# A change to a kernel

A Trainium2 kernel in raw Bass. Each change is traced through the code before it is run; then its result is given, and at the end why.

## The inputs

From the reference program:

~~~python
kernel_name = 'mk_decoder_preln_d1_seqx_r8_9d40ed'
~~~

The reference program's inputs, by name, type and shape:

~~~text
x: float32 [4, 512, 128]
ctx_1024: float32 [4, 77, 128]
L0_attn_w_norm_in: float32 [128]
L0_attn_conv_w: float32 [128, 4]
L0_attn_conv_b: float32 [128]
L0_attn_wq: float32 [128, 512]
L0_attn_wk: float32 [128, 512]
L0_attn_wv: float32 [128, 1024]
L0_attn_w_out: float32 [1024, 128]
L0_attn_w_spike: float32 [128, 512]
L0_attn_w_au: float32 [128, 64]
L0_attn_b_au: float32 [64]
L0_attn_w_ad: float32 [64, 512]
L0_attn_b_ad: float32 [512]
L0_attn_alpha_spike: float32 [1, 8, 64]
L0_attn_w_beta: float32 [128, 8]
L0_attn_b_beta: float32 [8]
L0_attn_beta_spike: float32 [1, 8, 64]
L0_attn_w_hn: float32 [8, 128]
L0_attn_w_u1: float32 [128, 64]
L0_attn_b_u1: float32 [64]
L0_attn_w_u2: float32 [64, 128]
L0_attn_b_u2: float32 [128]
L0_attn_w_ffn: float32 [128]
L0_attn_w_ff1: float32 [128, 512]
L0_attn_w_ff3: float32 [128, 512]
L0_attn_w_ff2: float32 [512, 128]
L0_xattn_Wq: float32 [128, 1024]
L0_xattn_bq: float32 [1024]
L0_xattn_Wk: float32 [128, 1024]
L0_xattn_bk: float32 [1024]
L0_xattn_Wv: float32 [128, 1024]
L0_xattn_bv: float32 [1024]
L0_xattn_Wo: float32 [1024, 128]
L0_xattn_bo: float32 [128]
L0_xattn_ln_gamma: float32 [128]
L0_xattn_ln_beta: float32 [128]
L0_ffn_k0: bool [256, 512]
L0_ffn_k1: bool [512, 512]
L0_ffn_k2: bool [512, 128]
L0_ffn_s0: float32 []
L0_ffn_s1: float32 []
L0_ffn_s2: float32 []
~~~

## The kernel

This version passes the check below. Parts that the changes do not touch are left out, as marked.

~~~python
from contextlib import ExitStack
import concourse.bass as bass
from concourse import mybir
P = 128
F32 = mybir.dt.float32
U32 = mybir.dt.uint32
U8 = mybir.dt.uint8
ACT = mybir.ActivationFunctionType
ALU = mybir.AluOpType
AX = mybir.AxisListType
VEC = {}
_at = 0
for _name, _n in (("conv_w", 4), ("conv_b", 1), ("w_norm", 1), ("b_ad", 4), ("alpha_spike", 4),
                  ("beta_spike", 4), ("b_au", 1), ("b_u1", 1), ("b_u2", 1), ("w_hn", 8), ("w_ffn", 1),
                  ("b_beta", 4), ("bq", 8), ("bk", 8), ("bv", 8), ("bo", 1), ("ln_gamma", 1),
                  ("ln_beta", 1), ("s0", 1), ("s1", 1), ("s2", 1)):
    VEC[_name] = (_at, _n)
    _at += _n
NVEC = _at
def decoder_kernel(nc, x, ctx_in, vec_in, wq, wk, w_spike, wv, w_out, w_au, w_ad, w_beta, w_u1, w_u2,
                   w_ff1, w_ff3, w_ff2, Wq, Wk, Wv, Wo, k0, k1, k2, out):
    B, T, D = x.shape
    TOK = B * T
    NT = TOK // P
    DK, DV = 64, 128
    HP = wq.shape[1] // P
    C = 64
    NC = T // C
    LEVELS = 6
    R = w_au.shape[1]
    FT = w_ff1.shape[1] // P
    XP = Wq.shape[1] // P
    XH = 2 * XP
    S = ctx_in.shape[1]
    CTX = B * S
    assert D == P and 2 * DK == P and DV == P and T == 512 and HP == 4 and XP == 8
    ctx = ExitStack()
    with ctx:
        def sb(name, shape, dt=F32):
# ... lines 40 to 46 stand in the diff
        aT, bT = gates[:, 0], gates[:, 1]
        zT = sb("zT", [P, TOK])
        hT = sb("hT", [P, TOK])
        wv_sb = sb("wv_sb", [P, HP, 2, DV])
        wu1_sb = sb("wu1_sb", [P, R])
        wu2_sb = sb("wu2_sb", [R, D])
        ident = sb("ident", [P, P])
        bdones = sb("bdones", [P, P])
        mean_w = sb("mean_w", [P, P])
        mask = sb("mask", [P, LEVELS, P])
        vec = sb("vec", [P, NVEC])
        WORK = 13800
        work = sb("work", [P, WORK])
        used = [0]
        def region(shape, of=work, cursor=used):
            n = 1
            for s in shape:
                n *= s
            flat = of[:, cursor[0]:cursor[0] + n]
            cursor[0] += n
            assert cursor[0] <= of.shape[1], cursor
            names = "abcd"[:len(shape)]
            if len(shape) == 1:
                return flat
            sizes = {c: s for c, s in zip(names[1:], shape[1:])}
            return flat.rearrange(f"p ({' '.join(names)}) -> p {' '.join(names)}", **sizes)
        def v(name, i=0, rows=P):
            return vec[0:rows, VEC[name][0] + i:VEC[name][0] + i + 1]
        primed = [sem("au_ok"), sem("sq_ok"), sem("ss_mm"), sem("bc_ok"), sem("qk_ok"), sem("nrm_inv"),
# ... lines 76 to 101 left out
        half = sb("half", [P, NT])
# ... lines 103 to 114 left out
        with nc.Block() as block:
            @block.sync
            def _(sp):
# ... lines 118 to 120 left out
                for dst, src in ((wsp_sb, w_spike.rearrange("d (a n) -> d a n", a=HP)),
# ... lines 122 to 125 left out
                                 (wv_sb[:, :, :, :], wv.rearrange("d (a b n) -> d a b n", a=HP, b=2)),
                                 (wu1_sb[:, :], w_u1), (wu2_sb[:, :], w_u2)):
                    sp.dma_start(dst, src).then_inc(w_loaded, 16)
            @block.gpsimd
            def _(gp):
                for s in primed:
                    gp.sem_inc(s, 1)
                gp.memset(half[:, :], -0.5).then_inc(consts, 1)
                gp.memset(h0T[:, :, 0:PAD], 0.0).then_inc(consts, 1)
                gp.memset(mean_w[:, :], 1.0 / D).then_inc(consts, 1)
                gp.memset(ident[:, :], 0.0).then_inc(consts, 1)
# ... lines 137 to 139 left out
                gp.affine_select(out=ident[:, :], in_=ident[:, :], compare_op=ALU.not_equal, fill=1.0,
# ... lines 141 to 147 left out
                keep_block(bdones[:, :].rearrange("p (a t) -> p a t", a=2), C, 2, C, C, 7)
                done = 9
                for l in range(LEVELS):
                    L = 1 << l
                    late = mask[:, l, :].rearrange("p (j s t) -> p j s t", s=2, t=L)[:, :, 1, :]
                    gp.memset(late, 1.0).then_inc(consts, 1)
                    gp.wait_ge(consts, done + 1)
                    keep_block(late, 2 * L, P // (2 * L), L, L, done + 1)
                    done += 3
                for i, (src, dst) in enumerate(((1, 2), (3, 4))):
                    gp.wait_ge(vn, (4, 8)[i])
                    gp.tensor_tensor(mom[:, dst, :], mom[:, src, :], half[:, :], ALU.pow).then_inc(pn, 1)
            N_CONST = 9 + 3 * LEVELS
            @block.vector
            def _(ve):
                ve.wait_ge(x_loaded, 16)
                ve.tensor_reduce(mom[:, 0, :], xn, AX.X, ALU.add).then_inc(vn, 1)
# ... lines 165 to 170 left out
                ve.tensor_reduce(mom[:, 0, :], sqn, AX.X, ALU.add).then_inc(setup, 1)
                ve.wait_ge(setup, 1)
                ve.tensor_scalar(mom[:, 1, :], mom[:, 0, :], 1.0 / D, 1e-5, ALU.mult, ALU.add).then_inc(vn, 1)
# ... lines 174 to 179 left out
                ve.tensor_reduce(mom[:, 0, :], sqn, AX.X, ALU.add).then_inc(vn, 1)
                ve.wait_ge(vn, 7)
                ve.tensor_scalar(mom[:, 3, :], mom[:, 0, :], 1.0 / D, 1e-6, ALU.mult, ALU.add).then_inc(vn, 1)
# ... lines 183 to 187 left out
                for b in range(B):
                    ve.tensor_scalar(conv[:, b], h0T[:, b, 0:T], v("conv_w", 0), v("conv_b"), ALU.mult, ALU.add)\
                        .then_inc(conv_ok, 1)
                for j in range(1, PAD + 1):
                    for b in range(B):
                        ve.wait_ge(conv_ok, B * (j - 1) + b + 1)
                        ve.scalar_tensor_tensor(conv[:, b], h0T[:, b, j:j + T], v("conv_w", j), conv[:, b],
                                                ALU.mult, ALU.add).then_inc(conv_ok, 1)
                for b in range(B):
                    ve.wait_ge(sig_ok, b + 1)
                    ve.tensor_tensor(hT[:, b * T:(b + 1) * T], conv[:, b], sig[:, b], ALU.mult).then_inc(h_ok, 1)
# ... lines 199 to 204 left out
            def _(ac):
                ac.wait_ge(vn, 3)
                ac.activation(sqn, zn, ACT.Square).then_inc(an, 1)
                for n in range(NT // 4):
                    ac.wait_ge(tr_mm, n + 1)
                    ac.copy(zT[:, n * 512:(n + 1) * 512], bank[n][:, :])
# ... lines 211 to 219 left out
            def _(pe):
                pe.wait_ge(consts, N_CONST)
                pe.wait_ge(x_loaded, 16)
                for k, (src, ready) in enumerate(((zn, 5), (hn, 9))):
                    pe.wait_ge(vn, ready)
                    for n in range(NT // 4):
                        for j in range(4):
                            last = pe.transpose(bank[4 * k + n][:, j * P:(j + 1) * P],
                                                src[:, 4 * n + j, :], ident[:, :])
# ... lines 229 to 231 left out
        with nc.Block() as block:
            @block.tensor
            def _(pe):
                for n in range(B * HP):
# ... lines 236 to 238 left out
                    pe.matmul(bank[n % len(bank)][:, :], wsp_sb[:, hp, :], hT[:, b * T:(b + 1) * T],
# ... lines 240 to 268 left out
        def qk_dst(j, tok):
            return (qT if j < HP else kT)[:, j % HP, tok]
        with nc.Block() as block:
            @block.vector
            def _(ve):
                ve.memset(neg_mem, 0.0).then_inc(fired, 1)
                with ve.Fori(0, B) as b:
                    def window(w):
                        done = (2 * b + w) * STEPS
                        ve.wait_ge(win_in, 2 * b + w + 1)
                        for j in range(STEPS):
                            now = win[:, w, :, j]
                            ve.wait_ge(fired, done + j + 1)
                            ve.scalar_tensor_tensor(now, neg_mem, -0.9, now, ALU.mult, ALU.add).then_inc(charged, 1)
# ... lines 283 to 287 left out
                    ve.scalar_tensor_tensor(auT[:, bass.ds(b * T, T)], bank[7][0:R, :], v("b_au", 0, R), au_sig,
                                            ALU.add, ALU.mult).then_inc(au_ok, 1)
                    ve.wait_ge(nrm_ok, b + 1)
                    ve.tensor_scalar(nrm_e, nrm, 1e-6, None, ALU.add).then_inc(nrm_add, 1)
# ... lines 292 to 295 left out
            def _(pe):
                pe.wait_ge(mconst, 6)
                with pe.Fori(0, B) as b:
                    tok = bass.ds(b * T, T)
                    pe.wait_ge(au_ok, at(b))
                    pe.matmul(bank[7][0:R, :], wau_sb[:, :], hT[:, tok], start=True, stop=True).then_inc(au_mm, 1)
# ... lines 302 to 305 left out
                    for j in range(NQK):
                        pe.wait_ge(sq_ok, at(b * NQK + j - 3)) if j >= 4 else pe.wait_ge(sq_ok, at(b * NQK))
                        pe.matmul(bank[j % 4][:, :], (wq_sb if j < HP else wk_sb)[:, j % HP, :], hT[:, tok],
# ... lines 309 to 318 left out
            def _(ac):
                with ac.Fori(0, B) as b:
                    tok = bass.ds(b * T, T)
                    ac.wait_ge(au_mm, b + 1)
                    ac.activation(au_sig, bank[7][0:R, :], ACT.Sigmoid, bias=v("b_au", 0, R)).then_inc(au_sg, 1)
                    for j in range(NQK):
                        ac.wait_ge(qk_mm, b * NQK + j + 1)
                        ac.copy(qk_dst(j, tok), bank[j % 4][:, :]).then_inc(raw_ok, 1)
                        ac.wait_ge(ss_mm, at(b * NQK + j - 1)) if j >= 2 else ac.wait_ge(ss_mm, at(b * NQK))
                        ac.activation(sq_buf[:, j % 2, :], bank[j % 4][:, :], ACT.Square).then_inc(sq_ok, 1)
# ... lines 329 to 331 left out
                    for j in range(NQK):
                        ac.wait_ge(bc_mm, b * NQK + j + 1)
                        ac.wait_ge(qk_ok, at(b * NQK + j - 1)) if j >= 2 else ac.wait_ge(qk_ok, at(b * NQK))
                        ac.copy(inv_bc[:, j % 2, :], bank[5 + j % 2][:, :]).then_inc(bc_ok, 1)
            @block.gpsimd
            def _(gp):
# ... lines 338 to 344 left out
                for par in range(2):
                    gp.wait_ge(mconst, 3 + par)
                    for j in range(NQK):
                        last = gp.tensor_copy(pick[:, j, 2 * j + par:2 * j + par + 1], bdones[:, C * par:C * par + 1])
# ... lines 349 to 352 left out
                with gp.Fori(0, B) as b:
                    tok = bass.ds(b * T, T)
# ... lines 355 to 363 left out
                    for j in range(NQK):
                        gp.wait_ge(bc_ok, at(b * NQK + j + 1))
                        gp.tensor_tensor(qk_dst(j, tok), qk_dst(j, tok), inv_bc[:, j % 2, :], ALU.mult)\
# ... lines 367 to 380 left out
        with nc.Block() as block:
            @block.tensor
            def _(pe):
                with pe.Fori(0, B) as b:
                    tok = bass.ds(b * T, T)
                    for g in range(NG):
                        n, s = b * NG + g, g % 2
                        pe.wait_ge(beta_ok, at(n - 1)) if g else pe.wait_ge(beta_ok, at(n))
                        pe.matmul(bank[4 * s + 2][:, :], wbeta_rep[:, g].rearrange("p a b -> p (a b)"),
                                  hT[:, tok], start=True, stop=False)
                        pe.matmul(bank[4 * s][:, :], wad_sb[:, g, :], auT[:, tok], start=True, stop=True)\
# ... lines 392 to 398 left out
            def _(ve):
                ve.tensor_scalar(spk[:, 0, :], aT[:, 0, 0:T], 1.0, None, ALU.is_gt).then_inc(spk_ok, 1)
                with ve.Fori(0, B) as b:
                    tok = bass.ds(b * T, T)
                    for g in range(NG):
                        n, s = b * NG + g, g % 2
                        g1, tok1 = (g + 1, tok) if g + 1 < NG else (0, bass.ds((b + 1) % B * T, T))
# ... lines 406 to 410 left out
                        ve.scalar_tensor_tensor(zal[:, s, :], spk[:, s, :], v("alpha_spike", g), bank[4 * s][:, :],
                                                ALU.mult, ALU.add).then_inc(zal_ok, 1)
                        ve.wait_ge(cnt_mm, n + 1)
                        ve.wait_ge(al0_ok, at(n + 1))
                        ve.scalar_tensor_tensor(aT[:, g, tok], bank[4 * s + 1][:, :], 0.0, al0[:, s, :],
                                                ALU.is_equal, ALU.max).then_inc(alpha_ok, 1)
                        ve.wait_ge(be0_ok, n + 1)
                        ve.scalar_tensor_tensor(bT[:, g, tok], bank[4 * s + 1][:, :], 0.0, be0[:, s, :],
                                                ALU.is_gt, ALU.mult).then_inc(beta_ok, 1)
            @block.scalar
            def _(ac):
                with ac.Fori(0, B) as b:
                    for g in range(NG):
                        n, s = b * NG + g, g % 2
                        ac.wait_ge(zal_ok, n + 1)
                        ac.wait_ge(beta_ok, at(n - 1)) if g >= 2 else ac.wait_ge(beta_ok, at(b * NG))
                        ac.activation(al0[:, s, :], zal[:, s, :], ACT.Sigmoid, bias=v("b_ad", g)).then_inc(al0_ok, 1)
                        ac.wait_ge(beta_mm, at(n + 1))
                        ac.activation(be0[:, s, :], bank[4 * s + 2][:, :], ACT.Sigmoid, bias=v("b_beta", g))\
                            .then_inc(be0_ok, 1)
        used[0] = 0
        W = C // 2
        state = region([B, HP, DV])
        KS = region([2, HP, C])
        KQ = region([3, 2, HP, C])
        AQ = region([3, HP, C])
        E = region([2, LEVELS, HP, C])
        X = region([HP, C])
        XT = region([2, HP, C])
        Z = region([LEVELS, HP, C])
        KSn = region([2, HP, C])
        res = region([HP, DV])
        U = region([HP, DV])
        On = region([HP, DV])
        osq = region([HP, DV])
        decay = region([B, HP])
        tot_of = [None] + [region([2, HP, C >> l]) for l in range(1, LEVELS)]
# ... lines 448 to 455 stand in the diff
        keys_ok = sem("keys_ok")
        ks_ok = sem("ks_ok")
        tot_ok = sem("tot_ok")
        dec_ok = sem("dec_ok")
        lvl_mm = sem("lvl_mm")
        aq_ok = sem("aq_ok")
        e_ok = sem("e_ok")
        x_init = sem("x_init")
        x0_mm, x0_ok = sem("x0_mm"), sem("x0_ok")
        z_mm, z_ok = sem("z_mm"), sem("z_ok")
        x_mm, x_ok = sem("x_mm"), sem("x_ok")
        xt_mm, xt_ok = sem("xt_mm"), sem("xt_ok")
        ksn_mm, ksn_ok = sem("ksn_mm"), sem("ksn_ok")
        res_mm, res_ok = sem("res_mm"), sem("res_ok")
        u_mm, u_ok = sem("u_mm"), sem("u_ok")
        o_mm, o_sq = sem("o_mm"), sem("o_sq")
        ms_ok, rr_ok, on_ok = sem("ms_ok"), sem("rr_ok"), sem("on_ok")
        s_mm, s_ok = sem("s_mm"), sem("s_ok")
        yout_mm, yout_ok = sem("yout_mm"), sem("yout_ok")
        ROUNDS = NC * B
        NKQ = LEVELS + 1
        NKS = LEVELS
        NTOT = LEVELS - 1
        NINV = LEVELS - 1
        NX = NINV - 1
        NZERO = 5
        NFOLD = LEVELS + 1
        head_rows = [slice(C * par, C * par + C) for par in range(2)]
        def first_half(t, l):
            return t.rearrange("p a (j s t) -> p a j s t", s=2, t=1 << l)[:, :, :, 0, :]
        def second_half(t, l):
            return t.rearrange("p a (j s t) -> p a j s t", s=2, t=1 << l)[:, :, :, 1, :]
# ... lines 488 to 497 stand in the diff
                self.it, self.b = it, it % B
                self.tok = slice(self.b * T + c * C, self.b * T + c * C + C)
                self.two, self.three = it % 2, it % 3
        def rounds(body):
            def at_round(i):
                return Round(i) if 0 <= i < ROUNDS else None
            for i in range(-3, ROUNDS + 1):
                body(*[at_round(i + k) for k in (-1, 0, 1, 2, 3)])
        with nc.Block() as block:
            @block.gpsimd
            def _(gp):
                for t in (state, E, Z):
                    gp.memset(t, 0.0).then_inc(zeroed, 1)
                gp.memset(ms[:, 2, :], -0.5).then_inc(zeroed, 1)
                gp.memset(ms[:, 3, :], 1e-6).then_inc(zeroed, 1)
                gp.wait_ge(zeroed, NZERO)
                def keys(n):
                    if n.it >= 2:
                        gp.wait_ge(ksn_mm, n.it - 1)
                    gp.tensor_tensor(KS[:, n.two], kT[:, :, n.tok], bT[:, :, n.tok], ALU.mult).then_inc(keys_ok, 1)
                def products(n):
                    if n.it:
                        gp.wait_ge(kq_ok, n.it * NKQ)
                    a = aT[:, :, n.tok].rearrange("p a (j s) -> p a j s", s=2)
                    gp.tensor_tensor(tot_of[1], a[:, :, :, 0].unsqueeze(1).broadcast_to([P, 2, HP, W]),
                                     a[:, :, :, 1].unsqueeze(1).broadcast_to([P, 2, HP, W]), ALU.mult)\
                        .then_inc(tot_ok, 1)
                    for l in range(1, NTOT):
# ... lines 526 to 530 left out
                    gp.tensor_tensor(decay[:, n.b, :], tot_of[NTOT][:, 0, :, 0], tot_of[NTOT][:, 0, :, 1],
                                     ALU.mult).then_inc(dec_ok, 1)
                def suffix(n, l):
                    first = first_half(KS[:, n.two], l)
                    if l == 0:
                        by = aT[:, :, n.tok].rearrange("p a (j s) -> p a j s", s=2)[:, :, :, 1:2]
                    else:
                        by = tot_of[l][:, 0].rearrange("p a (j s) -> p a j s", s=2)[:, :, :, 1:2]\
                            .broadcast_to([P, HP, W >> l, 1 << l])
                    gp.wait_ge(lvl_mm, n.it * LEVELS + l + 1)
# ... lines 541 to 545 left out
                def root(n):
                    gp.wait_ge(o_sq, n.it + 1)
                    gp.tensor_tensor(ms[:, 0, :], ms[:, 0, :], ms[:, 3, :], ALU.add).then_inc(ms_ok, 1)
                    gp.wait_ge(ms_ok, n.it + 1)
                    gp.tensor_tensor(ms[:, 1, :], ms[:, 0, :], ms[:, 2, :], ALU.pow).then_inc(rr_ok, 1)
                def body(prev, cur, nxt, aft, aft2):
                    if prev:
                        root(prev)
# ... lines 554 to 566 left out
            def _(ve):
                for l in range(LEVELS):
                    halves = mask[:, l, :].rearrange("p (x j s t) -> p x j s t", x=2, s=2, t=1 << l)[:, :, :, 1, :]
                    ve.tensor_tensor(late_mask[:, l].rearrange("p (j t) -> p j t", t=1 << l), halves[:, 0], halves[:, 1],
                                     ALU.add).then_inc(folded, 1)
                ve.tensor_tensor(eye, ident[:, 0:C], ident[:, C:2 * C], ALU.add).then_inc(folded, 1)
                ve.wait_ge(zeroed, NZERO)
                ve.wait_ge(folded, NFOLD)
                def prefixes(n):
                    if n.it >= 3:
                        ve.wait_ge(s_mm, n.it - 2)
                    ve.scalar_tensor_tensor(KQ[:, n.three, 0], kT[:, :, n.tok], -1.0, aT[:, :, n.tok],
                                            ALU.mult, ALU.mult)
                    ve.tensor_tensor(KQ[:, n.three, 1], qT[:, :, n.tok], aT[:, :, n.tok], ALU.mult).then_inc(kq_ok, 1)
                def prefix(n, l):
                    ve.wait_ge(lvl_mm, n.it * LEVELS + l + 1)
                    ve.wait_ge(kq_ok, n.it * NKQ + l + 1)
                    if l == 0:
                        second = KQ[:, n.three].rearrange("p x a (j s) -> p x a j s", s=2)[:, :, :, :, 1]
                        by = aT[:, :, n.tok].rearrange("p a (j s) -> p a j s", s=2)[:, :, :, 0].unsqueeze(1)\
                            .broadcast_to([P, 2, HP, W])
                    else:
                        second = second_half(KQ[:, n.three].rearrange("p x a t -> p (x a) t"), l)
                        by = tot_of[l].rearrange("p x a (j s) -> p (x a) j s", s=2)[:, :, :, 0:1]\
                            .broadcast_to([P, 2 * HP, W >> l, 1 << l])
                        ve.wait_ge(tot_ok, n.it * NTOT + l)
                    ve.tensor_tensor(second, second, by, ALU.mult).then_inc(kq_ok, 1)
                def diagonal(n):
                    ve.tensor_tensor(AQ[:, n.three], diag_out, eye.unsqueeze(1).broadcast_to([P, HP, C]), ALU.mult)\
                        .then_inc(aq_ok, 1)
                    ve.wait_ge(aq_ok, n.it + 1)
                def keep(n, l):
                    mk = late_mask[:, l].rearrange("p (j t) -> p j t", t=1 << l).unsqueeze(1)\
                        .broadcast_to([P, HP, W >> l, 1 << l])
                    ps = level_out(l)
                    ve.tensor_tensor(second_half(E[:, n.two, l], l), ps[:, :, 0], mk, ALU.mult)
                    if l:
                        ve.wait_ge(e_ok, n.it * LEVELS + l)
                    ve.copy_predicated(second_half(AQ[:, n.three], l), mk.bitcast(U32), ps[:, :, 1]).then_inc(e_ok, 1)
                def start_x(n):
                    ve.wait_ge(e_ok, n.it * LEVELS + 1)
                    if n.it >= 2:
                        ve.wait_ge(u_mm, n.it - 1)
                    ve.tensor_tensor(XT[:, n.two], E[:, n.two, 0], eye.unsqueeze(1).broadcast_to([P, HP, C]), ALU.add)\
                        .then_inc(x_init, 1)
# ... lines 612 to 618 stand in the diff
                    ve.tensor_tensor(at_, at_, packed(psXT, l), ALU.add).then_inc(xt_ok, 1)
                def update(n):
                    ve.wait_ge(dec_ok, n.it + 1)
# ... lines 622 to 634 stand in the diff
                        if l == NINV:
                            if aft:
                                start_x(aft)
                            if aft2:
                                prefixes(aft2)
                        if nxt and l < NINV:
                            add_x(nxt, l)
                        if nxt:
                            add_xt(nxt, l)
                        if aft:
                            prefix(aft, l)
                            keep(aft, l)
                        if prev and l == 2:
                            normalise(prev)
                        if cur and l == 4:
                            update(cur)
                    if aft2:
                        prefix(aft2, 0)
                        diagonal(aft2)
                        keep(aft2, 0)
                rounds(body)
            @block.tensor
            def _(pe):
                pe.wait_ge(zeroed, NZERO)
                pe.wait_ge(folded, NFOLD)
                def level(n, l):
                    pe.wait_ge(kq_ok, n.it * NKQ + l + 1)
                    if l == 0:
# ... lines 663 to 680 stand in the diff
                    pe.wait_ge(x_ok, n.it * NX)
                    for hp in range(HP):
                        for rows in head_rows:
                            last = pe.matmul(x0_out[rows, hp], XT[rows, n.two, hp], eye[rows], start=True, stop=True)
# ... lines 685 to 694 stand in the diff
                    if l == 1:
                        pe.wait_ge(x0_ok, n.it + 1)
                    else:
# ... lines 698 to 704 stand in the diff
                    pe.wait_ge(z_ok, n.it * NINV + l)
                    if l >= 2:
# ... lines 707 to 718 stand in the diff
                    for hp in range(HP):
                        for rows in head_rows:
                            last = pe.matmul(packed(psXT, l)[rows, hp], Z[rows, l, hp],
                                             second_half(XT[:, n.two], l)[rows, hp], start=True, stop=True)
# ... lines 723 to 776 stand in the diff
                        if nxt:
                            make_z(nxt, l)
                        if cur:
                            if l == 1:
                                values(cur)
                            if l == 2:
                                correct(cur)
                            if l == 3:
# ... lines 785 to 803 stand in the diff
                        level(aft2, 0)
                    if aft:
                        turn_ks(aft)
                rounds(body)
            @block.scalar
            def _(ac):
# ... lines 810 to 816 stand in the diff
                def keep_ks(n):
                    ac.wait_ge(ksn_mm, n.it + 1)
# ... lines 819 to 840 stand in the diff
                        if nxt:
                            copy_z(nxt, l)
                        if cur and l == 2:
# ... lines 844 to 851 stand in the diff
                        copy_start(aft)
                        keep_ks(aft)
                rounds(body)
        late = gates[:, :, :, :].rearrange("p g a t -> p (g a t)")
        late_at, used[0] = [0], 0
        def late_region(shape):
            return region(shape, late, late_at)
        wff1_sb = late_region([FT * P])
        wff3_sb = late_region([FT * P])
        wff2_sb = late_region([FT, D])
        Wq_sb = late_region([XP, P])
        Wk_sb = late_region([XP, P])
        Wv_sb = late_region([XP * P])
        Wo_sb = late_region([XP, D])
        N0 = k0.shape[1]
        F2 = N0 // P
        w0_sb = late_region([2, N0])
        w1_sb = late_region([F2, k1.shape[1]])
        w2_sb = late_region([F2, D])
        k0_sb = late_region([2 * N0 // 4]).bitcast(U8).rearrange("p (a n) -> p a n", a=2)
        k1_sb = late_region([F2 * k1.shape[1] // 4]).bitcast(U8).rearrange("p (a n) -> p a n", a=F2)
        k2_sb = late_region([F2 * D // 4]).bitcast(U8).rearrange("p (a n) -> p a n", a=F2)
        NTB = T // P
        Q2 = late_region([XP, T])
        XO = Q2
        wout_sb = region([2 * HP, D])
        ctx_sb = region([B, D])[0:S]
        ctxT = region([B, S])
# ... lines 880 to 884 left out
        FH = hT[:, :].rearrange("p (f t) -> p f t", f=FT)
# ... lines 886 to 919 left out
        with nc.Block() as block:
            @block.sync
            def _(sp):
                sp.dma_start(ctx_sb, ctx_in.rearrange("b s d -> s b d")).then_inc(ctx_ld, 16)
                sp.dma_start(wout_sb, w_out.rearrange("(h v) d -> v h d", v=DV)).then_inc(wout_ld, 16)
                for dst, src in ((wff1_sb, w_ff1), (wff3_sb, w_ff3),
# ... lines 926 to 932 left out
                    sp.dma_start(dst, src).then_inc(tw, 16)
# ... lines 934 to 945 left out
            def _(gp):
                gp.memset(KB, 0.0).then_inc(kb_zero, 1)
                gp.wait_ge(tw, TW_SIGN)
                gp.tensor_scalar(w0_sb, k0_sb, 2.0, -1.0, ALU.mult, ALU.add).then_inc(signs, 1)
                gp.tensor_scalar(w1_sb, k1_sb, 2.0, -1.0, ALU.mult, ALU.add).then_inc(signs, 1)
                gp.tensor_scalar(w2_sb, k2_sb, 2.0, -1.0, ALU.mult, ALU.add).then_inc(signs, 1)
# ... lines 952 to 955 left out
                gp.tensor_tensor(centre_w, ident[:, :], mean_w[:, :], ALU.subtract).then_inc(signs, 1)
                def root(b, k):
                    gp.wait_ge(n_eps, b * NORMS + k + 1)
                    gp.tensor_tensor(stat[:, 1], stat[:, 0], half[:, 0:NTB], ALU.pow).then_inc(n_rs, 1)
# ... lines 960 to 971 left out
            def _(pe):
                pe.wait_ge(ctx_ld, 16)
                for j in range(B):
                    last = pe.transpose(bank[0][:, j * S:(j + 1) * S], ctx_sb[:, j, :], ident[0:S, 0:S])
# ... lines 976 to 986 left out
                def spread_root(b, k):
                    pe.wait_ge(n_rs, b * NORMS + k + 1)
                    for n in range(NTB):
                        last = pe.matmul(bank[3][:, n * P:(n + 1) * P], stat[:, 1, n:n + 1].broadcast_to([P, P]),
                                         ident[:, :], start=True, stop=True)
                    last.then_inc(n_bc, 1)
                def front_u1(tok):
                    pe.matmul(bank[1][0:R, :], wu1_sb[:, :], zT[:, tok], start=True, stop=True).then_inc(u1_mm, 1)
                def front_out(tok, heads):
                    for h in heads:
                        last = pe.matmul(bank[0][:, :], wout_sb[:, h, :], (qT, kT)[h % 2][:, h // 2, tok],
# ... lines 998 to 1008 left out
                with pe.Fori(0, B) as b:
# ... lines 1010 to 1014 left out
                    for f in range(FT):
                        if f >= 2:
                            pe.wait_ge(ff_ok, b * FT + f - 1)
                        for j, w in enumerate((wff1_sb, wff3_sb)):
# ... lines 1019 to 1021 left out
                    for f in range(FT):
                        pe.wait_ge(ff_ok, b * FT + f + 1)
                        pe.matmul(bank[0][:, :], wff2_sb[:, f, :], FH[:, f, :], start=f == 0, stop=False,
                                  skip_group_check=True)
                    pe.wait_ge(x_in, b * 16 + 16)
                    for n in range(NTB):
                        last = pe.matmul(bank[0][:, n * P:(n + 1) * P], x_nat[:, n, :], ident[:, :],
                                         start=False, stop=True, skip_group_check=True)
# ... lines 1030 to 1052 left out
                    def scores(n):
                        pe.wait_ge(sub_ok, at(b * 3 * NTB + 3 * n))
                        for j, (a0, na) in enumerate(NP3):
# ... lines 1056 to 1062 left out
                    for n in range(NTB):
                        i = b * NTB + n
                        pe.wait_ge(pr_ok, i + 1)
                        for q in range(4):
# ... lines 1067 to 1071 left out
                            for h in range(4):
                                last = pe.transpose(bank[q % 3][0:S, h * P:(h + 1) * P], PR[:, n % 2, 4 * q + h, :], ident[:, :])
# ... lines 1074 to 1079 left out
                        for h in range(XH):
                            a, par = h // 2, h % 2
                            last = pe.matmul((bank[3], bank[7])[a // 4][DK * par:DK * par + DK, (a % 4) * P:(a % 4 + 1) * P],
# ... lines 1083 to 1121 left out
                    for n in range(NTB):
                        last = pe.transpose(bank[5][:, n * P:(n + 1) * P], m[5][:, n * P:(n + 1) * P], ident[:, :])
                    last.then_inc(yt2_mm, 1)
            @block.scalar
            def _(ac):
                ac.wait_ge(ctx_mm, 1)
                ac.copy(ctxT, bank[0][:, 0:B * S].rearrange("p (b s) -> p b s", b=B)).then_inc(ctx_ok, 1)
                def square(src):
                    ac.activation(m[1], src, ACT.Square).then_inc(n_sq, 1)
# ... lines 1131 to 1143 left out
                with ac.Fori(0, B) as b:
# ... lines 1145 to 1153 left out
                    ac.copy(m[0], bank[2][:, :]).then_inc(cen_out, 1)
                    ac.wait_ge(kb_mm, b + 1)
                    for j in range(2):
                        for par in range(2):
                            rows = slice(DK * par, DK * par + DK)
                            for a in range(4):
                                last = ac.activation(KB[rows, 4 * j + a, par, :],
                                                     bank[j][rows, a * S:(a + 1) * S], ACT.Identity,
                                                     bias=vec[rows, VEC["bk"][0] + 4 * j + a:VEC["bk"][0] + 4 * j + a + 1])
                            last.then_inc(kb_ok, 1)
                    ac.copy(cb, ctxT[:, bass.ds(b, 1), :].squeeze(1)).then_inc(cb_ok, 1)
# ... lines 1165 to 1168 left out
                    for j in range(2):
                        ac.copy(VB[:, j * 512:(j + 1) * 512], bank[2 + j][0:S, :]).then_inc(vb_ok, 1)
# ... lines 1171 to 1173 left out
                    def keep_turned(n, q):
# ... lines 1175 to 1177 left out
                        ac.copy(PT[:, 4 * q:4 * q + 4, :], bank[q % 3][0:S, :].rearrange("p (h t) -> p h t", h=4))\
# ... lines 1179 to 1199 left out
                    ac.copy(m[0], bank[2][:, :]).then_inc(cen_out, 1)
# ... lines 1201 to 1203 left out
                    ac.copy(m[0], bank[2][:, :]).then_inc(cen_out, 1)
# ... lines 1205 to 1214 left out
                    ac.copy(m[6], bank[5][:, :]).then_inc(row_done, 1)
            @block.vector
            def _(ve):
                def factors(b, k):
                    ve.wait_ge(n_mm, b * NORMS + k + 1)
                    ve.tensor_scalar(stat[:, 0], bank[3][:, 0:NTB], EPS[k], None, ALU.add).then_inc(n_eps, 1)
# ... lines 1221 to 1227 left out
                def front_act(row):
                    ve.wait_ge(u1_sig, row + 1)
                    ve.scalar_tensor_tensor(u1_act, bank[1][0:R, :], v("b_u1", 0, R), u1_gate,
                                            ALU.add, ALU.mult).then_inc(u1_ok, 1)
# ... lines 1232 to 1235 left out
                def front_y1(row, tok):
                    ve.wait_ge(gated, row + 1)
                    ve.tensor_tensor(m[3], m[2], zT[:, tok], ALU.add).then_inc(y1_ok, 1)
# ... lines 1239 to 1241 left out
                with ve.Fori(0, B) as b:
# ... lines 1243 to 1251 left out
                    ve.tensor_tensor(m[4], m[3], bank[0][:, :], ALU.add).then_inc(x1_ok, 1)
                    factors(b, 1)
                    ve.tensor_tensor(m[3], m[0], bank[3][:, :], ALU.mult).then_inc(n_out, 1)
                    def less_max(n):
                        i = b * NTB + n
                        ve.wait_ge(pt_mm, at(i * 4 - 4)) if n >= 2 else ve.wait_ge(pt_mm, at(b * NTB * 4))
                        for j, (a0, na) in enumerate(NP3):
# ... lines 1259 to 1261 left out
                            ve.tensor_reduce(smx[:, n % 2, 0, heads], ps, AX.X, ALU.max).then_inc(mx_ok, 1)
# ... lines 1263 to 1266 left out
                    def inverse_sum(n):
                        i = b * NTB + n
                        ve.wait_ge(exp_ok, i + 1)
                        ve.tensor_reduce(smx[:, n % 2, 1, :], PR[:, n % 2], AX.X, ALU.add).then_inc(sum_ok, 1)
# ... lines 1271 to 1288 left out
                    ve.scalar_tensor_tensor(m[5], bank[0][:, :], v("bo"), m[3], ALU.add, ALU.add).then_inc(wo_ok, 1)
# ... lines 1290 to 1293 left out
                    ve.scalar_tensor_tensor(m[4], m[3], v("ln_beta"), m[4], ALU.add, ALU.add).then_inc(x2_ok, 1)
# ... lines 1295 to 1301 left out
                    ve.scalar_tensor_tensor(m[5], bank[4][:, :], v("s2"), m[4], ALU.mult, ALU.add).then_inc(y_ok, 1)
_OUT = "out_dram"
def pack_vectors(a, np):
    rows = {
# ... lines 1306 to 1319 left out
    packed = np.zeros((P, NVEC), np.float32)
    for name, (at, n) in VEC.items():
        r = rows[name]
        packed[:r.shape[0], at:at + n] = r
    return packed
def kernel(**inputs):
# ... lines 1326 to 1329 left out
    arrays = {"x": a["x"], "ctx": a["ctx_1024"], "vec": pack_vectors(a, np)}
# ... lines 1331 to 1344 left out
~~~

## The check

Each version is built for the chip and then run in the instruction-level simulator with its race detector on. The run must end, and the outputs must be finite and agree with the reference within bounds. A version can fail by a data race, a semaphore race, a deadlock, NaN or inf, wrong values, a read of memory that it has not written, or a refusal by the build. The simulator fills memory that was never written with NaN and refuses most reads of bytes that still belong to an earlier tile.

## Change 1, to the kernel above

~~~diff
--- before.py
+++ after.py
@@ -40,7 +40,8 @@
             return ctx.enter_context(nc.sbuf_tensor(name, shape, dt))
         def sem(name):
             return ctx.enter_context(nc.semaphore(name))
-        bank = [ctx.enter_context(nc.psum_tensor(f"bank{i}", [P, 512], F32)) for i in range(8)]
+        banks = ctx.enter_context(nc.psum_tensor("banks", [P, 8 * 512], F32))
+        bank = [banks[:, 512 * i:512 * i + 512] for i in range(8)]
         qT = sb("qT", [P, HP, TOK])
         kT = sb("kT", [P, HP, TOK])
         gates = sb("gates", [P, 2, HP, TOK])
@@ -448,8 +449,13 @@
         late_mask = region([LEVELS, W])
         eye = region([C])
         ms = mom[:, 0:4, 0:HP]
-        psL = bank[0:2]
-        psZ, psX, psXT, psR, psO, psT = bank[2:8]
+        def paired(k):
+            return banks[:, k * 512:(k + 2) * 512].rearrange("p (a n) -> p a n", a=HP)
+        psL, psR, psOT = paired(0), paired(2), paired(4)
+        psZX, psXT = bank[6], bank[7]
+        diag_out, level_at = psL[:, :, 0:C], psL[:, :, C:2 * C]
+        value_out, ksn_out = psR[:, :, 0:DV], psR[:, :, DV:DV + C]
+        o_out, turned = psOT[:, :, 0:DV], psOT[:, :, DV:2 * DV]
         zeroed = sem("zeroed")
         folded = sem("folded")
         kq_ok = sem("kq_ok")
@@ -488,10 +494,13 @@
         def packed(ps, l):
             return ps[:, 0:HP * W].rearrange("p (a j t) -> p a j t", a=HP, t=1 << l)
         def level_out(l):
-            return psL[l % 2][:, 0:2 * HP * W].rearrange("p (a x j t) -> p a x j t", a=HP, x=2, t=1 << l)
-        diag_out = psL[0][:, HP * C:2 * HP * C].rearrange("p (a t) -> p a t", a=HP)
-        whole = [t[:, 0:HP * C].rearrange("p (a t) -> p a t", a=HP) for t in (psX, psXT)]
-        x0_out, ksn_out = whole
+            return level_at.rearrange("p a (x j t) -> p a x j t", x=2, t=1 << l)
+        x0_out = psZX[:, 0:HP * C].rearrange("p (a t) -> p a t", a=HP)
+        crossed = [(par, 2 * ((par + swap) % 2) + s) for s in range(2) for swap in range(2) for par in range(2)]
+        def from_head(par, hp):
+            return head_rows[par], hp
+        def to_time(par, hp):
+            return head_rows[hp // 2], 2 * par + hp % 2
         class Round:
             def __init__(self, it):
                 c = it // B
@@ -612,7 +621,7 @@
                 def add_x(n, l):
                     ve.wait_ge(x_mm, n.it * NX + l)
                     at_ = first_half(X, l)
-                    ve.tensor_tensor(at_, at_, packed(psX, l), ALU.add).then_inc(x_ok, 1)
+                    ve.tensor_tensor(at_, at_, packed(psZX, l), ALU.add).then_inc(x_ok, 1)
                 def add_xt(n, l):
                     ve.wait_ge(xt_mm, n.it * NINV + l)
                     at_ = second_half(XT[:, n.two], l)
@@ -622,13 +631,13 @@
                     ve.wait_ge(s_mm, n.it + 1)
                     for hp in range(HP):
                         ve.scalar_tensor_tensor(state[:, n.b, hp, :], state[:, n.b, hp, :],
-                                                decay[:, n.b, hp:hp + 1], psR[:, hp * DV:(hp + 1) * DV],
+                                                decay[:, n.b, hp:hp + 1], value_out[:, hp],
                                                 ALU.mult, ALU.add).then_inc(s_ok, 1)
                 def normalise(n):
                     ve.wait_ge(rr_ok, n.it + 1)
                     if n.it:
                         ve.wait_ge(yout_mm, n.it)
-                    ve.tensor_tensor(On, psO[:, :].rearrange("p (a n) -> p a n", a=HP),
+                    ve.tensor_tensor(On, o_out,
                                      ms[:, 1, :].unsqueeze(2).broadcast_to([P, HP, DV]), ALU.mult).then_inc(on_ok, 1)
                 def body(prev, cur, nxt, aft, aft2):
                     for l in range(1, NINV + 1):
@@ -663,18 +672,18 @@
                         pe.wait_ge(keys_ok, n.it + 1)
                     else:
                         pe.wait_ge(ks_ok, n.it * NKS + l)
-                    if n.it or l >= 2:
-                        pe.wait_ge(e_ok, n.it * LEVELS + l - 1)
+                    if n.it or l:
+                        pe.wait_ge(e_ok, n.it * LEVELS + l)
                     if l == 0:
-                        for hp in range(HP):
-                            for rows in head_rows:
-                                pe.matmul(diag_out[rows, hp], KS[rows, n.two, hp], qT[rows, hp, n.tok],
-                                          start=True, stop=True)
+                        for head in crossed:
+                            (rows, hp), (to, a) = from_head(*head), to_time(*head)
+                            pe.matmul(diag_out[to, a], KS[rows, n.two, hp], qT[rows, hp, n.tok],
+                                      start=True, stop=True)
                     late = KQ[:, n.three].rearrange("p x a (j s t) -> p a x j s t", s=2, t=1 << l)[:, :, :, :, 1, :]
-                    for hp in range(HP):
-                        for rows in head_rows:
-                            last = pe.matmul(level_out(l)[rows, hp], KS[rows, n.two, hp], late[rows, hp],
-                                             start=True, stop=True)
+                    for head in crossed:
+                        (rows, hp), (to, a) = from_head(*head), to_time(*head)
+                        last = pe.matmul(level_out(l)[to, a], KS[rows, n.two, hp], late[rows, hp],
+                                         start=True, stop=True)
                     last.then_inc(lvl_mm, 1)
                 def turn_start(n):
                     pe.wait_ge(x_init, n.it + 1)
@@ -685,10 +694,11 @@
                     last.then_inc(x0_mm, 1)
                 def turn_ks(n):
                     pe.wait_ge(ks_ok, (n.it + 1) * NKS)
-                    pe.wait_ge(xt_ok, n.it * NINV)
-                    for hp in range(HP):
-                        for rows in head_rows:
-                            last = pe.matmul(ksn_out[rows, hp], KS[rows, n.two, hp], eye[rows], start=True, stop=True)
+                    if n.it >= 2:
+                        pe.wait_ge(s_ok, (n.it - 1) * HP)
+                    for head in crossed:
+                        (rows, hp), (to, a) = from_head(*head), to_time(*head)
+                        last = pe.matmul(ksn_out[to, a], KS[rows, n.two, hp], eye[rows], start=True, stop=True)
                     last.then_inc(ksn_mm, 1)
                 def make_z(n, l):
                     pe.wait_ge(e_ok, n.it * LEVELS + l + 1)
@@ -698,7 +708,7 @@
                         pe.wait_ge(x_ok, n.it * NX + l - 1)
                     for hp in range(HP):
                         for rows in head_rows:
-                            last = pe.matmul(packed(psZ, l)[rows, hp], E[rows, n.two, l, hp], first_half(X, l)[rows, hp],
+                            last = pe.matmul(packed(psZX, l)[rows, hp], E[rows, n.two, l, hp], first_half(X, l)[rows, hp],
                                              start=True, stop=True)
                     last.then_inc(z_mm, 1)
                 def make_x(n, l):
@@ -707,12 +717,10 @@
                         pe.wait_ge(xt_ok, n.it * NINV + l - 1)
                     for hp in range(HP):
                         for rows in head_rows:
-                            last = pe.matmul(packed(psX, l)[rows, hp], XT[rows, n.two, hp],
+                            last = pe.matmul(packed(psZX, l)[rows, hp], XT[rows, n.two, hp],
                                              first_half(Z[:, l], l)[rows, hp], start=True, stop=True)
                     last.then_inc(x_mm, 1)
                 def make_xt(n, l):
-                    if l == 1:
-                        pe.wait_ge(ksn_ok, n.it + 1)
                     pe.wait_ge(z_ok, n.it * NINV + l)
                     if l >= 2:
                         pe.wait_ge(xt_ok, n.it * NINV + l - 1)
@@ -723,54 +731,55 @@
                     last.then_inc(xt_mm, 1)
                 def values(n):
                     pe.wait_ge(s_ok, n.it * HP)
-                    for par, rows in enumerate(head_rows):
-                        pe.matmul(psR[rows, :], hT[:, n.tok], wv_sb[:, :, par, :], start=True, stop=False,
-                                  skip_group_check=True)
+                    pe.wait_ge(ksn_ok, min(n.it + 2, ROUNDS))
+                    for par in range(2):
+                        for half, to in enumerate(head_rows):
+                            pe.matmul(value_out[to, 2 * par:2 * par + 2], hT[:, n.tok],
+                                      wv_sb[:, 2 * half:2 * half + 2, par, :], start=True, stop=False,
+                                      skip_group_check=True)
                 def correct(n):
                     pe.wait_ge(kq_ok, (n.it + 1) * NKQ)
-                    for hp in range(HP):
-                        for rows in head_rows:
-                            last = pe.matmul(psR[rows, hp * DV:(hp + 1) * DV], KQ[rows, n.three, 0, hp],
-                                             state[rows, n.b, hp, :], start=False, stop=True, skip_group_check=True)
+                    for head in crossed:
+                        (rows, hp), (to, a) = from_head(*head), to_time(*head)
+                        last = pe.matmul(value_out[to, a], KQ[rows, n.three, 0, hp],
+                                         state[rows, n.b, hp, :], start=False, stop=True, skip_group_check=True)
                     last.then_inc(res_mm, 1)
                 def solve(n):
                     pe.wait_ge(res_ok, n.it + 1)
                     pe.wait_ge(xt_ok, (n.it + 1) * NINV)
                     for hp in range(HP):
                         for rows in head_rows:
-                            last = pe.matmul(psR[rows, hp * DV:(hp + 1) * DV], XT[rows, n.two, hp], res[rows, hp, :],
+                            last = pe.matmul(value_out[rows, hp], XT[rows, n.two, hp], res[rows, hp, :],
                                              start=True, stop=True)
                     last.then_inc(u_mm, 1)
                 def read_state(n):
                     pe.wait_ge(kq_ok, (n.it + 1) * NKQ)
                     if n.it:
-                        pe.wait_ge(on_ok, n.it)
-                    for hp in range(HP):
-                        for rows in head_rows:
-                            pe.matmul(psO[rows, hp * DV:(hp + 1) * DV], KQ[rows, n.three, 1, hp], state[rows, n.b, hp, :],
-                                      start=hp == 0, stop=False, skip_group_check=True)
+                        pe.wait_ge(yout_ok, n.it * 2)
+                    for head in crossed:
+                        (rows, hp), (to, a) = from_head(*head), to_time(*head)
+                        pe.matmul(o_out[to, a], KQ[rows, n.three, 1, hp], state[rows, n.b, hp, :],
+                                  start=a % 2 == 0, stop=False, skip_group_check=True)
                 def read_chunk(n):
                     pe.wait_ge(e_ok, (n.it + 1) * LEVELS)
                     pe.wait_ge(u_ok, n.it + 1)
                     for hp in range(HP):
                         for rows in head_rows:
-                            last = pe.matmul(psO[rows, hp * DV:(hp + 1) * DV], AQ[rows, n.three, hp], U[rows, hp, :],
+                            last = pe.matmul(o_out[rows, hp], AQ[rows, n.three, hp], U[rows, hp, :],
                                              start=False, stop=True, skip_group_check=True)
                     last.then_inc(o_mm, 1)
                 def write_state(n):
                     pe.wait_ge(ksn_ok, n.it + 1)
                     pe.wait_ge(u_ok, n.it + 1)
-                    for hp in range(HP):
-                        for rows in head_rows:
-                            last = pe.matmul(psR[rows, hp * DV:(hp + 1) * DV], KSn[rows, n.two, hp], U[rows, hp, :],
-                                             start=True, stop=True)
+                    for head in crossed:
+                        (to, hp), (rows, a) = from_head(*head), to_time(*head)
+                        last = pe.matmul(value_out[to, hp], KSn[rows, n.two, a], U[rows, a, :],
+                                         start=True, stop=True)
                     last.then_inc(s_mm, 1)
                 def turn_out(n):
                     pe.wait_ge(on_ok, n.it + 1)
-                    if n.it:
-                        pe.wait_ge(yout_ok, n.it * 2)
-                    for hp in range(HP):
-                        last = pe.transpose(psT[:, hp * P:(hp + 1) * P], On[:, hp, :], ident[:, :])
+                    for a in range(HP):
+                        last = pe.transpose(turned[:, a, :], On[:, a, :], ident[:, :])
                     last.then_inc(yout_mm, 1)
                 def body(prev, cur, nxt, aft, aft2):
                     for l in range(1, NINV + 1):
@@ -785,19 +794,18 @@
                                 solve(cur)
                             if l == 4:
                                 write_state(cur)
-                        if l == 5 and prev:
-                            turn_out(prev)
+                        if l == 5 and cur:
+                            read_chunk(cur)
                         if nxt:
                             if l < NINV:
                                 make_x(nxt, l)
                             make_xt(nxt, l)
                         if aft:
                             level(aft, l)
-                        if cur:
-                            if l == 3:
-                                read_state(cur)
-                            if l == 4:
-                                read_chunk(cur)
+                        if l == 3 and prev:
+                            turn_out(prev)
+                        if l == 4 and cur:
+                            read_state(cur)
                     if aft:
                         turn_start(aft)
                     if aft2:
@@ -810,7 +818,7 @@
                 ac.wait_ge(zeroed, NZERO)
                 def copy_z(n, l):
                     ac.wait_ge(z_mm, n.it * NINV + l)
-                    ac.copy(first_half(Z[:, l], l), packed(psZ, l)).then_inc(z_ok, 1)
+                    ac.copy(first_half(Z[:, l], l), packed(psZX, l)).then_inc(z_ok, 1)
                 def copy_start(n):
                     ac.wait_ge(x0_mm, n.it + 1)
                     ac.copy(X, x0_out).then_inc(x0_ok, 1)
@@ -819,22 +827,23 @@
                     ac.copy(KSn[:, n.two], ksn_out).then_inc(ksn_ok, 1)
                 def keep_res(n):
                     ac.wait_ge(res_mm, n.it + 1)
-                    ac.copy(res, psR[:, :].rearrange("p (a n) -> p a n", a=HP)).then_inc(res_ok, 1)
+                    ac.copy(res, value_out).then_inc(res_ok, 1)
                 def keep_u(n):
                     ac.wait_ge(u_mm, n.it + 1)
-                    ac.copy(U, psR[:, :].rearrange("p (a n) -> p a n", a=HP)).then_inc(u_ok, 1)
+                    ac.copy(U, value_out).then_inc(u_ok, 1)
                 def squares(n):
                     ac.wait_ge(o_mm, n.it + 1)
                     if n.it:
                         ac.wait_ge(rr_ok, n.it)
                     for hp in range(HP):
-                        last = ac.activation(osq[:, hp, :], psO[:, hp * DV:(hp + 1) * DV], ACT.Square,
+                        last = ac.activation(osq[:, hp, :], o_out[:, hp], ACT.Square,
                                              scale=DV ** -0.5, accum_out=ms[:, 0, hp:hp + 1])
                     last.then_inc(o_sq, 1)
                 def keep_out(n):
                     ac.wait_ge(yout_mm, n.it + 1)
                     for par, dst in enumerate((qT, kT)):
-                        ac.copy(dst[:, :, n.tok], psT[:, :].rearrange("p (a x t) -> p a x t", a=HP, x=2)[:, :, par, :])\
+                        ac.copy(dst[:, :, n.tok].rearrange("p (x s) t -> p s x t", s=2),
+                                turned[:, 2 * par:2 * par + 2].rearrange("p s (x t) -> p s x t", x=2))\
                             .then_inc(yout_ok, 1)
                 def body(prev, cur, nxt, aft, aft2):
                     for l in range(1, NINV + 1):
@@ -844,8 +853,8 @@
                             keep_res(cur)
                         if cur and l == 3:
                             keep_u(cur)
-                    if prev:
-                        keep_out(prev)
+                        if prev and l == 4:
+                            keep_out(prev)
                     if cur:
                         squares(cur)
                     if aft:
~~~

### Trace

Step 1. Hunks in order.
- Eight bank tensors become one `banks` [P, 4096] with slices.
- `paired(k)` views two banks as [P, 4, 256]: `psL` is banks 0-1, `psR` 2-3, `psOT` 4-5; `psZX` is bank 6, `psXT` bank 7. `ksn_out` moves into `psR`, and `turned` sits beside `o_out`.
- `level_out`, `x0_out`, `crossed`, `from_head` and `to_time` are redefined.
- `add_x`, `update` and `normalise` read the new views.
- `level` waits for `e_ok` one count higher and writes crossed.
- `turn_ks` loses its `xt_ok` wait and gains an `s_ok` wait.
- `make_z` and `make_x` share bank 6.
- `make_xt` loses its `ksn_ok` wait.
- `values`, `correct`, `read_state` and `write_state` are crossed; `values` gains a `ksn_ok` wait, and `read_state` waits for `yout_ok`.
- `turn_out`, `read_state`, `read_chunk` and `keep_out` move in the round.

Step 2. Layout. `paired` puts slot a at 256 columns, so a = 0, 1 lie in the first bank and a = 2, 3 in the second. `to_time(par, hp)` gives rows hp//2 and slot 2*par + hp%2. `values` writes `value_out[to, 2*par:2*par+2]` from `wv_sb[:, 2*half:2*half+2, par, :]`: slot 2*par+s, rows half, head 2*half+s. These match. The output is 2 x 128 columns inside one bank. `write_state` maps back to rows par, slot hp, which agrees with `state` and `decay`. `keep_out` splits hp as (x s) and the row index as (x t): x = hp//2, s = hp%2, again consistent.

Step 3. Do the accumulation bits survive? `read_state` uses `start=a % 2 == 0`. `crossed` has s outermost, so the four s=0 matmuls come first, one per (bank, row half), and clear the bits there; s=1 finds its columns clear and overwrites. `read_chunk` then accumulates. The transposes of `turn_out(prev)` fall at l=3, before `read_state(cur)` at l=4, and the next ones come a body later, so nothing clears bits inside the group. `values` starts four separate bank x half regions, and `correct` adds. `turn_ks` also clears banks 2-3, but at the end of the body, after `update`.

Step 4. `turn_ks` in banks 2-3. In body i it handles n = i+2 and waits `s_ok` >= 4(i+1), which is `update(i)` finished; for n = 0, 1 no earlier user exists. `values(i+1)` waits `ksn_ok` >= i+3, which is `keep_ks(i+2)` finished. For the last round, `min(n.it + 2, ROUNDS)` caps the count at a value that is reached. KSn slot i%2 is free because `write_state(i)` precedes `s_ok`. This closes.

Step 5. Bank 6 shared by Z, X and x0. `make_x` waits for `z_ok` of the same level. `make_z(l)` waits x_ok n*NX + l-1, so `add_x` has read. `turn_start` waits `x_ok` n*4, and the preceding `make_xt(.,5)` on the PE has waited for the fifth `z_ok`. Level 1 waits for `x0_ok`. Every reader is covered.

Step 6. Banks 0-1. `level(n,l)` waits `e_ok` n*6 + l, so every earlier `keep` has read; both banks are now used by each level, and the raised count matches that. `diagonal` precedes `keep(.,0)` on the Vector queue. `keep(aft,l-1)` does not need `level(aft,l)`, so no cycle appears.

Step 7. Banks 4-5. `turn_out(prev)` waits for `on_ok`, after the ScalarE squares and the Vector read. `read_state(cur)` waits `yout_ok` 2i, both copies of round i-1. `keep_out` on ScalarE follows `copy_z(nxt,4)`, whose matmuls precede `read_state` on the PE. No deadlock.

Step 8. Row tiles. The Trainium skill's PSUM page says that TensorE writes from different row tiles must not meet in one bank x quadrant. In the crossed loops row tile par writes only its own bank. Uncrossed loops keep row tile and output half equal. The change from `read_state` to `read_chunk` mixes the two: in the last round, with no `nxt`, the next-to-last matmul (par 0, hp 3) writes bank 4 rows 64-127 from row tile 0, and the second matmul of `read_chunk` writes those rows from row tile 64. Its waits on `e_ok` and `u_ok` do not cover `read_state`. This stays a possible conflict; whether the detector models it is not shown.

Step 9. Bank 7 after the removed waits. `psXT` is written by `make_xt` and read by `add_xt`. Levels l >= 2 wait for `xt_ok`. At l = 1 the only wait left is z_ok n*5+1. Formerly `turn_ks(n)` waited `xt_ok` n*NINV, i.e. `add_xt(n-1,5)` finished, before the same bank was reused. Does something else now order `add_xt(n-1,5)` before `make_xt(n,1)`?

Take middle n. `add_xt(n-1,5)` runs in Vector body n-2, l=5, followed by `keep(n,5)`. At the end of PE body n-2, `level(aft2=n+1, 0)` waits `e_ok` (n+1)*6, which is `keep(n,5)`, later on the same strict FIFO. Covered.

Take the last, n = ROUNDS-1. Body ROUNDS-3 has aft = ROUNDS-1 and aft2 = None, so `level(aft2, 0)` is not issued. The remaining PE waits from there:
- `level(n,5)`: `kq_ok` n*7+6 and `e_ok` n*6+5, both from Vector l=4, and `ks_ok` n*6+5 from GpSimd.
- `turn_start(n)`: `x_init` n+1, from `start_x(aft)`, which stands before `add_xt(nxt, l)` in the l=5 iteration; `x_ok` n*4 comes from l=4.
- `turn_ks(n)`: `s_ok` (n-1)*4, from `update` at l=4; `ks_ok` comes from GpSimd, whose printed wait is `lvl_mm`, and lines 541-545 are left out.
- Next body, `make_z(n,1)`: `e_ok` n*6+2 and `x0_ok`, the latter a ScalarE copy of `turn_start`.
- `values(n-1)`: `s_ok` (n-1)*4 and `ksn_ok`, ScalarE again.
- `make_x` and `make_xt(n,1)`: `z_ok`, a ScalarE copy.

None reaches past `start_x` on the Vector queue. `solve(n-1)` waits `xt_ok` n*5, but at l=3, after the write. So the Vector read of bank 7 by `add_xt(ROUNDS-2, 5)` and the PE write by `make_xt(ROUNDS-1, 1)` have no printed ordering.

Step 10. Operands. ScalarE and Vector read two PSUM banks in one instruction, which the Trainium skill's advanced-details page allows; each Vector instruction has one PSUM tensor input. Each matmul output remains within a bank, and no memory is read before it is written.

Step 11. Weighing. Layout, accumulation, deadlock and legality close. The removed `xt_ok` wait leaves a write-after-read on bank 7 unordered in the last round, independent of values; in time the read would likely finish early, so numbers would be right. A second possible conflict is that of step 8. The forecast is a data race, with some doubt for the unseen suffix lines.

Verdict before the run: it fails with a data race (chance of passing: 27 in 100).

### Result

The version failed with a data race.

~~~text
PsumBankConflict: PSUM bank conflict (core 0): PE WRITE(banks) and the earlier PE WRITE(banks) both use PSUM bank 4, partitions 64-95, and nothing orders them: the earlier instruction is PE instruction #647 and engine PE is only synchronized with PE instructions through #624. PSUM collision: two Tensor Engine matmuls from different row tiles (stationary operands at SBUF partitions 0 and 64, tiling mode 64x64) write the same PSUM bank quadrant (partitions 64-127 and 64-127) without ordering. The PE array runs different row tiles of one tiling mode concurrently; on trn2 this is NRT error 1004 (PSUM_COLLISION) at 4 or more fp32 columns per matmul and silently wrong sums at 1-2 columns.
Prior Instruction I-5894 :  PE Matmult out=[dt.float32@banks_set+264448:[[4096, 64], [1, 128]]] in=[dt.float32@work_set+384:[[13800, 64], [1, 128]], dt.float32@work_set+3008:[[13800, 64], [1, 64]]] start_tensor_calc=False stop_tensor_calc=False tile_size=(64, 64) tile_position=(0, 64) 
Current Instruction I-5909 :  PE Matmult out=[dt.float32@banks_set+264192:[[4096, 64], [1, 128]]] in=[dt.float32@work_set+894464:[[13800, 64], [1, 128]], dt.float32@work_set+887296:[[13800, 64], [1, 64]]] start_tensor_calc=False stop_tensor_calc=True tile_size=(64, 64) tile_position=(64, 64) 
~~~

## Trying a fix

Step 8 names this pair: I-5894 is `read_state` (par 0, hp 3, tile 0,64), I-5909 the `read_chunk` matmul at tile 64,64, both in bank 4; PE is synchronized through #624, short of #647. The late `read_state` also trails `write_state`; step 9's bank 7 gap is mended too.

~~~diff
--- before.py
+++ after.py
@@ -723,6 +723,5 @@
                 def make_xt(n, l):
                     pe.wait_ge(z_ok, n.it * NINV + l)
-                    if l >= 2:
-                        pe.wait_ge(xt_ok, n.it * NINV + l - 1)
+                    pe.wait_ge(xt_ok, n.it * NINV + l - 1)
                     for hp in range(HP):
                         for rows in head_rows:
@@ -762,4 +761,5 @@
                                   start=a % 2 == 0, stop=False, skip_group_check=True)
                 def read_chunk(n):
+                    pe.wait_ge(s_mm, n.it + 1)
                     pe.wait_ge(e_ok, (n.it + 1) * LEVELS)
                     pe.wait_ge(u_ok, n.it + 1)
@@ -794,4 +794,5 @@
                                 solve(cur)
                             if l == 4:
+                                read_state(cur)
                                 write_state(cur)
                         if l == 5 and cur:
@@ -805,6 +806,4 @@
                         if l == 3 and prev:
                             turn_out(prev)
-                        if l == 4 and cur:
-                            read_state(cur)
                     if aft:
                         turn_start(aft)
~~~

With `read_state` before `write_state`, `s_mm` follows its matmuls: the wait in `read_chunk` orders the row tiles, and `update` and `prefixes` can no longer overwrite `state` or `KQ` early. `make_xt` at level 1 waits for the previous round's last `add_xt`. `keep_out` depends only on PE work issued before `read_state`, so no cycle appears. The unseen GpSimd lines leave a modest risk; a pass is likely. Chance of passing: 86 in 100.

The patched version passed the check.

The pass confirms that the `s_mm` wait, with `read_state` ahead of `write_state`, removes the reported conflict; the patched version was not run on a chip. It cures the fault. It gives up the late place of `read_state`, so `write_state` now queues behind `yout_ok`, and `read_chunk` waits for `write_state` too. No run tried the other hunks without the `make_xt` hunk, so the bank 7 race is not proven.

## Why change 1 failed

The rule, from the message and the Trainium skill's PSUM page: different row tiles of one tiling mode must not write one bank x quadrant unordered, and queue order does not suffice. The kernel before the change had `psO[rows, ...]` fed from the same `rows`, so each row tile kept its own quadrants.

On a chip, the page reports error 1004 for such writes of 4 or more columns; these have 128. In round 0 `make_z(nxt, 5)` lies between; in the last round nothing does, so a collision there is likely, not run.

The trace in hindsight. The reported cause is step 8's, but the trace ranked step 9's first, so the outcome was forecast mainly from another pair.

The result settles step 8's doubt about the detector. The message's offsets fit round 0, so the detector reports the pair in a round with `nxt` too.

Step 9's bank 7 write-after-read recounts correctly on the printed lines and rests on left-out GpSimd lines; no run shows it.

No step follows `state` and `KQ` through the move of `read_state` to l=4. There it stood after `write_state`, whose `s_mm` frees `update` to overwrite `state` and `prefixes(aft2)` to overwrite the same slot of `KQ`. On the printed lines neither write was ordered after the read; no run reported it, and the patched version reads first.

Step 4's "for n = 0, 1 no earlier user exists" is false for n = 1: `turn_ks(0)` wrote the same `ksn_out` columns a body earlier, and `keep_ks(0)` must have read them. The order still holds, because `make_xt(0, 1)`, earlier on the PE than `turn_ks(1)`, waits for a `z_ok` that ScalarE raises after `keep_ks(0)`.

To carry over. When matmul outputs are remapped so that a row tile writes another half's partitions, check each pair of matmul groups in the same bank x quadrant, not only successive ones, for a completion wait or an explicit drain between different row tiles of one tiling mode; queue order on the PE does not give one.
